# A change to a kernel

A Trainium2 kernel in raw Bass. Each change is traced through the code before it is run; then its result is given, and at the end why.

## The inputs

The reference program's inputs, by name, type and shape:

~~~text
L0_attn_x: float32 [4, 512, 256]
L0_attn_wq: float32 [256, 256]
L0_attn_bq: float32 [256]
L0_attn_wk: float32 [256, 256]
L0_attn_bk: float32 [256]
L0_attn_wv: float32 [256, 256]
L0_attn_bv: float32 [256]
L0_attn_wg: float32 [256, 256]
L0_attn_bg: float32 [256]
L0_attn_wo: float32 [256, 256]
L0_attn_bo: float32 [256]
L0_attn_gn_w: float32 [256]
L0_attn_gn_b: float32 [256]
L0_attn_gamma: float32 [16]
L0_ffn_gate_kernel: float32 [256, 8]
L0_ffn_w0_kernel: float32 [8, 256, 512]
L0_ffn_w1_kernel: float32 [8, 256, 512]
L0_ffn_wo_kernel: float32 [8, 512, 256]
L0_c: float32 [4, 256]
L0_wmod: float32 [256, 1536]
~~~

## The kernel

This version passes the check below. Parts that the changes do not touch are left out, as marked.

~~~python
from contextlib import ExitStack
import concourse.bass as bass
from concourse import mybir
F32 = mybir.dt.float32
F32R = mybir.dt.float32r
I32 = mybir.dt.int32
U32 = mybir.dt.uint32
ALU = mybir.AluOpType
ACT = mybir.ActivationFunctionType
AX = mybir.AxisListType
P = 128
B, S, D = 4, 512, 256
H, DH = 16, 16
FT = D // P
HPT = H // FT
# ... lines 16 to 29 left out
CH = 64
NCH = S // CH
PAIRS = 4
# ... lines 33 to 57 left out
class Ring:
    def __init__(self, items, banks, full, drained):
        self.place = {(b, n): i for i, (b, n, _) in enumerate(items)}
# ... lines 61 to 74 left out
def adaln_block(nc, x, wq, bq, wk, bk, wv, bv, wg, bg, wo, bo, gn_w, gn_b, gamma,
                gate_k, w0, w1, wo_e, c, wmod, out):
    ctx = ExitStack()
    with ctx:
        offset = {}
        def sb(name, shape, dt=F32):
            offset[name] = nc.sbuf_base
            return ctx.enter_context(nc.sbuf_tensor(name, shape, dt))
        def sem(name):
            return ctx.enter_context(nc.semaphore(name))
# ... lines 85 to 87 left out
        gsc_dram = nc.dram_tensor("gsc_dram", [B, 3 * D], F32, kind="Internal").ap()
        xs = sb("xs", [P, B * NC, D])
        wq_s, wk_s, wv_s, wg_s, wo_s = (sb(n, [P, FT, D]) for n in ("wq_s", "wk_s", "wv_s", "wg_s", "wo_s"))
# ... lines 91 to 98 stand in the diff
        hmask = sb("hmask", [P, HPT])
        par, bqp, blk32 = sb("par", [P, 2]), sb("bqp", [P, 2, FT]), sb("blk32", [P, 2 * DH])
        erow_i, erow = sb("erow_i", [P, E], I32), sb("erow", [P, E])
# ... lines 102 to 106 left out
        dmask = sb("dmask", [P, PAIRS, FT, 2, CH])
        qdec = sb("qdec", [P, FT, CH + 1])
        kdec = sb("kdec", [P, H])
        gch = sb("gch", [P, FT, 2 * DH, NCH - 1])
# ... lines 111 to 116 left out
        stm, state = (parts[:, u, 0:FT * 2 * DH * (NCH - 1)]
                      .rearrange("p (f d c) -> p f d c", f=FT, c=NCH - 1) for u in range(2))
        qT = parts
        kT, qd = sb("kT", [P, FT, S]), sb("qd", [P, FT, S])
        qeo = sb("qeo", [P, FT, NCH, 2, CH])
# ... lines 122 to 124 left out
        sm = sb("sm", [P, SETS, PAIRS, 2, FT, 2, CH])
# ... lines 126 to 128 left out
        gst, gmv, gav, gd, gd2, gve, grs, gA, gt, gB = (
            sb("gst", [P, FT, 2, 6]), sb("gmv", [P, FT, 2]), sb("gav", [P, FT, 2]), sb("gd", [P, FT]),
            sb("gd2", [P, FT]), sb("gve", [P, FT]), sb("grs", [P, FT]), sb("gA", [P, FT]),
            sb("gt", [P, FT]), sb("gB", [P, FT]))
# ... lines 133 to 137 left out
        wob = sb("wob", [P, FT, D])
        tmpl = z[:, :, :].rearrange("p k n -> p (k n)")[:, 0:ROW]
        modrow, msgn, mmag = (we[:, E - 2, u * D:(u + 1) * D] for u in range(3))
# ... lines 141 to 146 stand in the diff
        vd, vt, pk = sb("vd", [P, NC]), sb("vt", [P, NC]), sb("pk", [P, 2, NC])
        carry = sb("carry", [P, NC + 1, E])
        carry_early = sb("carry_early", [P, E])
# ... lines 150 to 168 left out
        w1_hi, w1_lo = half("w1_hi", [P, FT * F], "parts", 0), half("w1_lo", [P, FT * F], "kT", 0)
# ... lines 170 to 176 left out
        ps = [ctx.enter_context(nc.psum_tensor(f"ps{i}", [P, 512], F32)) for i in range(8)]
        ret = [ps[0], ps[1]]
        up_ps = [[ps[2], ps[3]], [ps[0], ps[1]]]
        down_ps = ps[6][:, 0:D]
        front = Ring(front_items(), ps[2:6], sem("front_full"), {"act": sem("front_act"), "dve": sem("front_dve")})
# ... lines 182 to 196 stand in the diff
        xn_ready, qt_ready, qd_ready, z_ready, z_done = sems(
            "xn_ready qt_ready qd_ready z_ready z_done")
        pv_done, st_masked, state_ready = sems("pv_done st_masked state_ready")
        gn_stat, gn_full, gn_dev, gn_ab, ro_ready, prod_ready = sems(
            "gn_stat gn_full gn_dev gn_ab ro_ready prod_ready")
        x2_out, x2_last, shift2, h2n_ready, h2m_ready, h2_ready, row_ready = sems(
            "x2_out x2_last shift2 h2n_ready h2m_ready h2_ready row_ready")
        vd_ready, vt_ready, msk_ready, idx_ready, scattered = sems(
            "vd_ready vt_ready msk_ready idx_ready scattered")
        pad_ready, pad_early, pad_out, tls_ready, table_pe, tab_ready = sems(
            "pad_ready pad_early pad_out tls_ready table_pe tab_ready")
        row_in = sems("row_in0 row_in1")
        rt_full, rt_dve, row_used, up0_full, up1_full, th_done, in_done, it_full, it_act, dn_full, y_done = sems(
# ... lines 210 to 216 stand in the diff
                return i // 2 + 1
            return loop_loads[0] + s // 2 + 1
# ... lines 219 to 236 left out
        def heads(ap, pairs):
            base = [list(d) for d in ap.ap]
            return bass.AP(ap.tensor, ap.offset, [base[0], [4 * DH, pairs], [3 * DH, 2], [1, DH]])
# ... lines 240 to 246 stand in the diff
            return ps[7] if b == B - 1 and name in LATER else tail.bank(b, name)
        def tail_free(b, name):
            return tail.free(b, name, 1 if b == B - 1 and name in LATER else None)
        def table_ps(rnd, name):
            return (ps[7] if rnd else tail.bank(B - 1, name))[:, D:2 * D]
        def ret_of(r, ft):
            return ret[r][:, ft * NC * CH:(ft + 1) * NC * CH].rearrange("p (t n) -> p t n", n=CH)
        def wait(eng, pair):
            if pair is not None:
                eng.wait_ge(pair[0], pair[1])
# ... lines 257 to 264 left out
        def _(sp):
            def load_x(b):
                sp.dma_start(xs[:, b * NC:(b + 1) * NC, :], x_v[b]).then_inc(x_in[b], 16)
            def load_expert(e):
                for o, w, k, n in we_v:
                    sp.dma_start(we[:, e, o:o + k * n].rearrange("p (k n) -> p k n", k=k),
                                 w[e].rearrange("(k p) n -> p k n", p=P)).then_inc(we_in, 16)
            sp.dma_start(c_s, c).then_inc(c_in, 16)
            load_x(0)
            sp.dma_start(wmod_s[:, :, 0:2 * D], wmod_v[:, :, 0:2 * D]).then_inc(wmod_in, 16)
            for s, d in ((wq_s, wq), (wk_s, wk), (wv_s, wv)):
                sp.dma_start(s[:, :, :], wk_v(d)).then_inc(w_in, 16)
            sp.dma_start(wmod_s[:, :, 2 * D:6 * D], wmod_v[:, :, 2 * D:6 * D]).then_inc(wmod_late, 16)
            sp.dma_start(wg_s[:, :, :], wk_v(wg)).then_inc(wg_in, 16)
            for b in range(1, B):
                load_x(b)
            sp.dma_start(wo_s[:, :, :], wk_v(wo)).then_inc(wo_in, 16)
            sp.dma_start(gate_s[:, :, :], wk_v(gate_k)).then_inc(wo_in, 16)
            sp.wait_ge(modrow_ready, 1)
# ... lines 284 to 287 left out
            def load_ga(b):
                sp.dma_start(ga_bc[:, b % 2, :], gsc_dram[b, 0:D].partition_broadcast(P)).then_inc(ga_in[b % 2], 16)
            def load_sbcb(b):
                sp.dma_start(sbcb[:, :], gsc_dram[b, D:3 * D].partition_broadcast(P)).then_inc(sbcb_in, 16)
# ... lines 292 to 297 left out
            def fill_gb(b):
                if b:
                    sp.wait_ge(scattered, SCATTERS * b)
                for t in range(NC):
                    sp.dma_start(h2[:, t, GB:ROW], gb_dram[b].partition_broadcast(P)).then_inc(gb_rows, 16)
# ... lines 303 to 356 left out
        def _(pool):
# ... lines 358 to 367 left out
            g.affine_select(out=blk3, in_=blk3, compare_op=ALU.is_ge, fill=0.0, base=0,
                            pattern=[[-DH, HPT], [0, DH]], channel_multiplier=1).then_inc(const_ready, 1)
            g.affine_select(out=hmask[:, :], in_=hmask[:, :], compare_op=ALU.is_ge, fill=0.0, base=0,
                            pattern=[[-DH, HPT]], channel_multiplier=1).then_inc(const_ready, 1)
            pool.wait_ge(const_ready, 4)
            g.affine_select(out=blk3, in_=blk3, compare_op=ALU.is_ge, fill=0.0, base=DH - 1,
                            pattern=[[DH, HPT], [0, DH]], channel_multiplier=-1).then_inc(const_ready, 1)
            g.affine_select(out=hmask[:, :], in_=hmask[:, :], compare_op=ALU.is_ge, fill=0.0, base=DH - 1,
                            pattern=[[DH, HPT]], channel_multiplier=-1).then_inc(const_ready, 1)
# ... lines 377 to 395 left out
            def group_power(b):
                wait(pool, tail.drains(b, "gn"))
                g.tensor_tensor(grs[:, :], gve[:, :], mhalf[:, 0:FT], ALU.pow).then_inc(grstd, 1)
            def decay_q(b, ft):
                if b == 0 and ft == 0:
                    pool.wait_ge(setup_done, 1)
                pool.wait_ge(qt_ready, FT * b + ft + 1)
                g.tensor_tensor(qd[:, ft, :].rearrange("p (c n) -> p c n", c=NCH),
                                qT[:, ft, :].rearrange("p (c n) -> p c n", c=NCH),
                                qdec[:, ft, 0:CH].unsqueeze(1).broadcast_to([P, NCH, CH]),
                                ALU.mult).then_inc(qd_ready, 1)
            def modulate(b):
# ... lines 408 to 410 left out
                g.tensor_tensor(hv, hv, sbcb[:, D:2 * D].unsqueeze(1).broadcast_to([P, NC, D]),
                                ALU.mult).then_inc(h2m_ready, 1)
                pool.wait_ge(h2m_ready, b + 1)
                g.tensor_tensor(hv, hv, sbcb[:, 0:D].unsqueeze(1).broadcast_to([P, NC, D]),
                                ALU.add).then_inc(h2_ready, 1)
            def scale_wo(b):
# ... lines 417 to 419 left out
                g.tensor_tensor(wob[:, :, :], wo_s[:, :, :], ga_bc[:, b % 2:b % 2 + 1, :].broadcast_to([P, FT, D]),
                                ALU.mult).then_inc(wob_ready, 1)
# ... lines 422 to 427 stand in the diff
                pool.wait_ge(bog_ready, b + 1)
                g.tensor_tensor(xb, xb, bog.broadcast_to([P, NC, D]), ALU.add).then_inc(x1_ready, 1)
            def scatter(b, tiles):
                if 0 in tiles:
                    settle(pool, [(idx_ready, b + 1), (row_ready, b + 1), (gb_rows, 16 * NC * (b + 1)),
# ... lines 433 to 438 left out
            pool.wait_ge(const_ready, CONSTS)
            first_scale(0)
            for b in range(B):
# ... lines 442 to 450 left out
                if b == 0:
                    for later in range(1, B):
                        first_scale(later)
                    pool.wait_ge(wo_in, 16 * 2)
# ... lines 455 to 466 left out
            def add_rows(i, s, first=False):
# ... lines 468 to 471 left out
                g.indirect_dma_start(out, bass.IndirectOffsetOnAxis(
                    ap=meta[s % 4][:, TOK - D:TOK - D + 1].bitcast(I32), axis=0), ey[s % 2], None,
                    compute_op=ALU.add).then_inc(added, 16)
# ... lines 475 to 477 left out
            pool.wait_ge(prod_ready, FT * B)
# ... lines 479 to 496 left out
        @block.scalar
        def _(act):
# ... lines 499 to 514 stand in the diff
                    act.wait_ge(tail.full, tail.filled(b - 1, "stO"))
                for t in range(NC):
                    i = NC * b + t
# ... lines 518 to 525 left out
            def queries(b):
                for ft in range(FT):
                    act.wait_ge(front.full, front.filled(b, f"q{ft}"))
                    src = front.bank(b, f"q{ft}")[:, :]
                    a.activation(qT[:, ft, :], src, ACT.Identity, bias=bq_s[:, ft:ft + 1]).then_inc(qt_ready, 1)
                    for q in range(2):
                        last = a.activation(qeo[:, ft, :, q, :], src.rearrange("p (c n) -> p c n", c=NCH),
                                            ACT.Identity, scale=par[:, q:q + 1], bias=bqp[:, q, ft:ft + 1])
                    last.then_inc(front.drained["act"], 1)
            def keys(b, ft):
                act.wait_ge(front.full, front.filled(b, f"k{ft}"))
                a.activation(kT[:, ft, :], front.bank(b, f"k{ft}")[:, :], ACT.Identity,
                             bias=bk_s[:, ft:ft + 1]).then_inc(front.drained["act"], 1)
            def gate(b, ft):
                act.wait_ge(front.full, front.filled(b, f"g{ft}"))
                a.activation(z[:, ft, :], front.bank(b, f"g{ft}")[:, :], ACT.Identity,
                             bias=bg_s[:, ft:ft + 1]).then_inc(z_ready, 1)
                a.activation(th[:, ft, :], front.bank(b, f"g{ft}")[:, :], ACT.Tanh, scale=0.5,
                             bias=bgh_s[:, ft:ft + 1]).then_inc(z_ready, 1)
                act.wait_ge(z_ready, 2 * (FT * b + ft + 1))
                act.sem_inc(front.drained["act"], 1)
            def group_normed(b):
                act.wait_ge(gn_ab, b + 1)
                for ft in range(FT):
                    for r in range(2):
                        a.activation(ro[:, ft, :].rearrange("p (t r n) -> p t r n", r=2, n=CH)[:, :, r, :],
                                     ret_of(r, ft), ACT.Identity, scale=gA[:, ft:ft + 1],
                                     bias=gB[:, ft:ft + 1]).then_inc(ro_ready, 1)
# ... lines 554 to 558 left out
            def second_normed(b):
                act.wait_ge(shift2, b + 1)
                if b:
                    act.wait_ge(scattered, SCATTERS * b)
                for t in range(NC):
                    a.activation(h2[:, t, 0:D], tile_of_x(NC * b + t), ACT.Identity, scale=rs2[:, t:t + 1],
                                 bias=nmr2[:, t:t + 1]).then_inc(h2n_ready, 1)
            def top_tanh(b):
# ... lines 567 to 573 stand in the diff
            for b in range(B):
# ... lines 575 to 601 stand in the diff
            def turn_back(i, s):
                act.wait_ge(it_full, i + 3)
                act.wait_ge(dn_full, i + 1)
                a.copy(eit[s % 2], ps[5][:, :].rearrange("p (k n) -> p k n", k=KF)).then_inc(it_act, 1)
# ... lines 606 to 609 left out
            def weights_hi(i, s, which):
                if isinstance(i, int) and i == EARLY:
                    act.wait_ge(tab_ready, 4)
                    act.wait_ge(we_in, 16 * 3 * E)
# ... lines 614 to 630 left out
            second_normed(b)
# ... lines 632 to 637 left out
        def _(dve):
            v = nc.vector
            class Chain:
                def __init__(self, s):
                    self.s, self.k = s, 0
                def inc(self, ins):
                    ins.then_inc(self.s, 1)
                    self.k += 1
                def wait(self):
                    dve.wait_ge(self.s, self.k)
                def link(self, ins):
                    self.inc(ins)
                    self.wait()
            setup, ln1, fr, tl, tb = (Chain(s) for s in (setup_chain, ln1_chain, front_chain, tail_chain, table_chain))
            setup.inc(v.memset(ones[:, :], 1.0))
            setup.inc(v.memset(siluT[:, :, :], 0.0))
            setup.inc(v.memset(zeros, 0.0))
            setup.inc(v.memset(vx[:, :, :], 0.0))
            setup.inc(v.memset(carry[:, 0, :], 0.0))
            setup.inc(v.memset(h2[:, :, COMB:GB], 0.0))
            dve.wait_ge(tanh_c, 1)
            setup.link(v.scalar_tensor_tensor(out=c_t, in0=c_t, scalar=1.0, in1=c_s,
                                              op0=ALU.add, op1=ALU.mult))
            v.tensor_scalar(c_t, c_t, 0.5, None, ALU.mult).then_inc(silu_ready, 1)
            dve.wait_ge(setup_pe, 1)
            v.tensor_copy(siluT[:, :, 0:B], ps[4][:, 0:FT * B].rearrange("p (k b) -> p k b", k=FT))\
                .then_inc(silu_ready, 1)
            def norm_moments(chain, st, mv, ve, nm, ready):
                chain.wait()
                for t in range(NC):
                    chain.inc(v.bn_aggr(mv[:, t, :], st[:, t, :]))
                chain.wait()
                v.tensor_scalar(nm, mv[:, :, 0], -1.0, None, ALU.mult).then_inc(ready, 1)
                v.tensor_scalar(ve, mv[:, :, 1], EPS, None, ALU.add).then_inc(ready, 1)
            def first_stats(b):
                dve.wait_ge(x_in[b], 16)
                for t in range(NC):
                    ln1.inc(v.bn_stats(st1[:, t, :], tile_of_x(b * NC + t)))
# ... lines 676 to 698 stand in the diff
                                               zeros, 1.0, ALU.mult, ALU.add))
            setup.inc(v.memset(gch[:, :, :, 0:1], 0.0))
            setup.wait()
            for ft in range(FT):
                setup.inc(v.tensor_copy(gch[:, ft, :, 1:NCH - 1],
                                        qdec[:, ft, CH:CH + 1].unsqueeze(2).broadcast_to([P, 2 * DH, NCH - 2])))
                setup.inc(v.tensor_tensor(kdec[:, ft * HPT:(ft + 1) * HPT].rearrange("p (j q) -> p j q", q=2),
                                          dmask[:, :, ft, :, CH - 1],
                                          gam_bc[:, ft * HPT:(ft + 1) * HPT].rearrange("p (j q) -> p j q", q=2),
                                          ALU.mult))
# ... lines 709 to 714 stand in the diff
            setup.inc(v.tensor_copy(tile_f[:, :], tile_i[:, :]))
# ... lines 716 to 722 stand in the diff
                                                  op0=ALU.mult, op1=ALU.max))
                setup.link(v.tensor_scalar(mmag, mmag, 0.25, None, ALU.max))
                setup.inc(v.tensor_scalar(modrow[64:96, :], modrow[64:96, :], 1.0, None, ALU.add))
                for p0 in (0, 96):
                    last = v.scalar_tensor_tensor(out=modrow[p0:p0 + 32, :], in0=msgn[p0:p0 + 32, :], scalar=-1.0,
                                                  in1=mmag[p0:p0 + 32, :], op0=ALU.add, op1=ALU.mult)
                    setup.inc(last)
# ... lines 730 to 736 stand in the diff
            def rows_v(b, n, t0):
                dve.wait_ge(front.full, front.filled(b, n))
                for t in range(2):
                    ins = v.tensor_tensor(heads(vx[:, t0 + t, :], H // 2),
                                          front.bank(b, n)[:, t * D:(t + 1) * D]
                                          .rearrange("p (j q d) -> p j q d", q=2, d=DH),
                                          bv_bc[:, :].rearrange("p (j q d) -> p j q d", q=2, d=DH), ALU.add)
                    if t:
                        ins.then_inc(front.drained["dve"], 1)
                    else:
                        fr.inc(ins)
            def rows_k(b):
                for n, c0 in (("kd01", 0), ("kd23", 2)):
                    dve.wait_ge(front.full, front.filled(b, n))
                    v.tensor_tensor(kd[:, c0:c0 + 2, :].rearrange("p c (h d) -> p c h d", d=DH),
                                    front.bank(b, n)[:, :].rearrange("p (c h d) -> p c h d", c=2, d=DH),
                                    kdec[:, :].unsqueeze(1).unsqueeze(3).broadcast_to([P, 2, H, DH]),
                                    ALU.mult).then_inc(front.drained["dve"], 1)
            def states(b):
                dve.wait_ge(qd_ready, FT * b + FT)
                for r, n in enumerate(("stE", "stO")):
                    dve.wait_ge(tail.full, tail.filled(b, n))
                    for ft in range(FT):
                        src = tail.bank(b, n)[:, ft * NC * 2 * DH:(ft + 1) * NC * 2 * DH]\
                            .rearrange("p (t d) -> p t d", t=NC)
                        m = NC - r
                        ins = v.tensor_tensor(stm[:, ft, :, r:NCH - 1:2].rearrange("p d t -> p t d"), src[:, 0:m, :],
                                              blk32[:, :].unsqueeze(1).broadcast_to([P, m, 2 * DH]), ALU.mult)
# ... lines 765 to 771 left out
                v.tensor_tensor_scan(flat[0], flat[1], flat[2], 0.0, ALU.mult, ALU.add).then_inc(state_ready, 1)
            def gates(b, ft):
                dve.wait_ge(z_ready, 2 * (FT * b + ft + 1))
                v.scalar_tensor_tensor(out=z[:, ft, :], in0=th[:, ft, :], scalar=1.0, in1=z[:, ft, :],
                                       op0=ALU.add, op1=ALU.mult).then_inc(z_done, 1)
            def masks(b, u):
                if u:
                    dve.wait_ge(z_done, FT * b + (1 if b == B - 1 else FT))
                for j in range(PAIRS):
                    n = f"s{u}{j}"
                    dve.wait_ge(front.full, front.filled(b, n))
                    v.tensor_tensor(sm[:, u, j, :, :, :, :].rearrange("p t f q n -> p t (f q n)"),
                                    front.bank(b, n)[:, :].rearrange("p (t m) -> p t m", t=2),
                                    dmask[:, j, :, :, :].rearrange("p f q n -> p (f q n)").unsqueeze(1)
                                    .broadcast_to([P, 2, FT * 2 * CH]),
                                    ALU.mult).then_inc(front.drained["dve"], 1)
            def group_stats(b):
                dve.wait_ge(pv_done, SETS * b + SETS)
                for ft in range(FT):
                    for r in range(2):
                        tl.inc(v.bn_stats(gst[:, ft, r, :], ret[r][:, ft * NC * CH:(ft + 1) * NC * CH]))
                tl.wait()
                tl.inc(v.bn_aggr(gmv[:, 0, :], gst[:, 0, :, :]))
                v.bn_aggr(gmv[:, 1, :], gst[:, 1, :, :]).then_inc(gn_stat, 1)
            def group_center(b):
                dve.wait_ge(gn_full, b + 1)
                gb_ = tail.bank(b, "gn")
                tl.link(v.tensor_copy(gav[:, :, :], gb_[:, 0:2 * FT].rearrange("p (k m) -> p k m", k=FT)))
                tl.link(v.tensor_tensor(gd[:, :], gmv[:, :, 0], gav[:, :, 0], ALU.subtract))
                v.tensor_tensor(gd2[:, :], gd[:, :], gd[:, :], ALU.mult).then_inc(gn_dev, 1)
            def group_variance(b):
                dve.wait_ge(tail.full, tail.filled(b, "gn"))
                v.scalar_tensor_tensor(out=gve[:, :], in0=tail.bank(b, "gn")[:, 8:8 + FT], scalar=EPS,
# ... lines 805 to 814 stand in the diff
                    dve.wait_ge(ro_ready, 2 * FT * b + 2 * ft + 2)
                    v.tensor_tensor(ro[:, ft, :], ro[:, ft, :],
                                    z[:, ft, :],
                                    ALU.mult).then_inc(prod_ready, 1)
            def attention_out(b):
                dve.wait_ge(x1_ready, b + 1)
                for n, t0 in (("wo01", 0), ("wo23", 2)):
# ... lines 822 to 824 left out
                    v.tensor_tensor(xv, xv, att, ALU.add).then_inc(tail.drained["dve"], 1)
                    wait(dve, tail.drains(b, n))
                    for t in range(t0, t0 + 2):
                        tl.inc(v.bn_stats(st2[:, t, :], tile_of_x(NC * b + t)))
                norm_moments(tl, st2, mv2, ve2[:, :], nm2[:, :], ve2_ready)
# ... lines 830 to 833 left out
            def choose_top(b):
                wait(dve, tail.drains(b, "logits"))
                for t in range(NC):
                    tl.inc(v.max(mx[:, t, :], lg[:, t, :]))
                tl.wait()
                v.tensor_tensor(vd[:, :], mx[:, :, 0], mx[:, :, 1], ALU.subtract).then_inc(vd_ready, 1)
            def choose_places(b):
                for t in range(NC):
                    tl.inc(v.max_index(ix[:, t, :], mx[:, t, :], lg[:, t, :]))
                tl.wait()
                tl.link(v.tensor_copy(ixf[:, :, :], ix[:, :, 0:TOPK]))
                for k in range(TOPK):
                    tl.inc(v.tensor_tensor(oh[:, k, :, :], erow[:, :].unsqueeze(1).broadcast_to([P, NC, E]),
                                           ixf[:, :, k:k + 1].broadcast_to([P, NC, E]), ALU.is_equal))
                tl.wait()
                v.tensor_tensor(msk[:, :, :], oh[:, 0, :, :], oh[:, 1, :, :], ALU.add).then_inc(msk_ready, 1)
            def choose_weights(b):
# ... lines 851 to 855 left out
                tl.wait()
# ... lines 857 to 859 left out
                tl.wait()
                v.tensor_tensor(h2[:, :, COMB:COMB + E], cmb[:, 0, :, :], cmb[:, 1, :, :],
                                ALU.add).then_inc(row_ready, 1)
            def places(b):
# ... lines 864 to 868 left out
                v.tensor_tensor(pos[:, :, :], rk[:, 0:NC * E].rearrange("p (t e) -> p t e", e=E),
                                carry[:, 0:NC, :], ALU.add).then_inc(tail.drained["dve"], 1)
            def rows_of_tokens(b):
# ... lines 872 to 876 left out
                tl.wait()
# ... lines 878 to 894 left out
            def tiles_before(rnd):
                table_full(rnd, 1, "counts")
                ins = v.tensor_scalar(cnti[:, :], table_ps(rnd, "counts")[0:E, 0:1], float(P - 1) * rnd, None, ALU.add)
                if rnd:
                    tb.link(ins)
                else:
                    ins.then_inc(tail.drained["dve"], 1)
                    wait(dve, tail.drains(B - 1, "counts"))
                tb.link(v.tensor_scalar(cnti[:, :], cnti[:, :], 7, None, ALU.logical_shift_right))
                tb.link(v.tensor_copy(tlf[:, :], cnti[:, :]))
                v.tensor_tensor(tls[:, :], tlf[:, :], done[:, :], ALU.subtract).then_inc(tls_ready, 1)
            def tile_columns(rnd):
# ... lines 907 to 923 left out
                tb.link(v.tensor_tensor(tab[:, 0, :], row0, ine, ALU.mult))
                v.tensor_scalar(tab[:, 1, :], ine, ecol[:, 0:1], None, ALU.mult).then_inc(tls_ready, 1)
                if not rnd:
                    tb.link(v.tensor_scalar(done[:, :], stc[:, :], -1.0, float(EARLY), ALU.mult, ALU.add))
                    tb.link(v.scalar_tensor_tensor(out=done[:, :], in0=done[:, :], scalar=0.0, in1=tls[:, :],
                                                   op0=ALU.max, op1=ALU.min))
            def table_rows(rnd):
                table_full(rnd, 3, "fold")
                if rnd:
                    tb.link(v.tensor_copy(tabi[1][:, :, 0:EARLY], tabi[0][:, :, 0:EARLY]))
                lo, hi = (EARLY, N_TILES) if rnd else (0, EARLY)
                src = table_ps(rnd, "fold")
                v.tensor_scalar(tabi[rnd][:, 0, lo:hi], src[0:1, 128 + lo:128 + hi], float(PAD_ROW), None,
                                ALU.add).then_inc(tab_ready, 1)
# ... lines 938 to 945 left out
            for b in range(B):
                p, last = b - 1, b == B - 1
                if p >= 0:
# ... lines 949 to 953 left out
                    if p >= 1:
                        rows_of_tokens(p - 1)
# ... lines 956 to 974 stand in the diff
                states(b)
                if last:
# ... lines 977 to 993 left out
            def take_rows(i, s):
                dve.wait_ge(rt_full, i + 1)
                turned = ps[4][:, 0:D].rearrange("p (k n) -> p k n", k=FT)
                if early(i):
                    v.tensor_copy(rT[s % 2], turned).then_inc(rt_dve, 1)
                else:
                    v.tensor_copy(rT_hi[s % 2], turned).then_inc(rt_hi, 1)
                    dve.wait_ge(rt_hi, i + (1 - EARLY))
                    v.tensor_tensor(rT_lo[s % 2], turned, rT_hi[s % 2].bitcast(F32), ALU.subtract).then_inc(rt_dve, 1)
                dve.wait_ge(added_ok, i + 1)
                v.tensor_copy(meta[s % 4][:, :].bitcast(I32), rows[s % 2][:, D:ROW].bitcast(I32)).then_inc(row_used, 1)
            def silu_mul(i, s):
                dve.wait_ge(th_done, i + 1)
                v.scalar_tensor_tensor(out=eth[s % 2], in0=eth[s % 2], scalar=1.0, in1=up_ps[s % 2][0][:, :],
                                       op0=ALU.add, op1=ALU.mult).then_inc(in_done, 1)
# ... lines 1009 to 1076 left out
        def _(pe):
            mm, tr = nc.tensor.matmul, nc.tensor.transpose
            pe.wait_ge(silu_ready, 1)
            pe.wait_ge(const_ready, CONSTS)
            for k in range(FT):
                last = tr(ps[4][:, k * B:(k + 1) * B], c_t[:, k * P:(k + 1) * P], ident[0:B, 0:B])
            last.then_inc(setup_pe, 1)
            pe.wait_ge(silu_ready, 2)
            pe.wait_ge(wmod_in, 16)
            def mod_columns(bank, u, at):
# ... lines 1087 to 1089 left out
                                  wmod_s[:, k, at * D + m * P:at * D + (m + 1) * P], siluT[:, k, 0:B],
                                  start=k == 0, stop=k == FT - 1)
# ... lines 1092 to 1097 stand in the diff
                    if ft == 0:
                        pe.wait_ge(xn_ready, NC * b + NC)
                    wait(pe, front.free(b, n))
                    for t in range(NC):
                        last = tr(front.bank(b, n)[:, t * P:(t + 1) * P], xn[:, t, ft * P:(ft + 1) * P], ident[:, :])
# ... lines 1103 to 1110 left out
            def rows_k(b):
                wait(pe, front.drains(b, "k1"))
                for n, c0 in (("kd01", 0), ("kd23", 2)):
                    wait(pe, front.free(b, n))
                    for c in range(2):
                        for ft in range(FT):
                            last = tr(front.bank(b, n)[:, c * D + ft * P:c * D + (ft + 1) * P],
                                      kT[:, ft, (c0 + c) * P:(c0 + c + 1) * P], ident[:, :])
                    last.then_inc(front.full, 1)
            def rows_v(b, n, t0):
                wait(pe, front.free(b, n))
                for t in range(2):
                    for k in range(FT):
                        last = mm(front.bank(b, n)[:, t * D:(t + 1) * D], hT[:, k, (t0 + t) * P:(t0 + t + 1) * P],
                                  wv_s[:, k, :], start=k == 0, stop=k == FT - 1)
                last.then_inc(front.full, 1)
            def state_parts(b):
                wait(pe, front.drains(b, "kd23"))
                wait(pe, front.drains(b, "v23"))
                for n in ("stE", "stO"):
                    wait(pe, tail_free(b, n))
                for t in range(NC):
                    for ft in range(FT):
                        for r in range(2 if t < NC - 1 else 1):
                            for j in range(PAIRS):
                                at = (ft * NC + t) * 2 * DH
                                last = mm(tail.bank(b, "stO" if r else "stE")[32 * j:32 * j + 32, at:at + 2 * DH],
                                          kd[CH * r:CH * r + CH, t, ft * P + 32 * j:ft * P + 32 * j + 32],
                                          heads(vx[CH * r:CH * r + CH, t, ft * D + 64 * j:ft * D + 64 * j + 64], 1),
                                          start=True, stop=True, skip_group_check=True)
                last.then_inc(tail.full, 2)
# ... lines 1142 to 1157 left out
            def from_states(b):
# ... lines 1159 to 1162 left out
                else:
                    pe.wait_ge(modrow_ready, 1)
                    pe.wait_ge(mod2_ready, 2)
# ... lines 1166 to 1173 left out
            def values(b, u):
                wait(pe, front.drains(b, f"s{u}{PAIRS - 1}"))
                for t in range(2):
                    for i in range(FT):
                        for q in range(2):
                            for r in range(2):
                                ft = (i + r) % FT
                                c, tb = 4 * u + 2 * t + r, 2 * u + t
                                at = (ft * NC + tb) * CH
                                for j in range(PAIRS):
                                    v0 = ft * D + 64 * j + 32 * q
                                    last = mm(ret[r][32 * j:32 * j + 32, at:at + CH],
                                              vx[CH * r:CH * r + CH, tb, v0:v0 + 32],
                                              sm[CH * r:CH * r + CH, u, j, t, ft, q, :],
                                              start=False, stop=q == 1, skip_group_check=True)
                last.then_inc(pv_done, 1)
# ... lines 1190 to 1198 left out
            def out_rows(b):
                pe.wait_ge(wob_ready, b + 1)
                pe.wait_ge(prod_ready, FT * b + FT)
                for n, t0 in (("wo01", 0), ("wo23", 2)):
                    wait(pe, tail_free(b, n))
                    for t in range(2):
                        for k in range(FT):
                            last = mm(tail.bank(b, n)[:, t * D:(t + 1) * D], ro[:, k, (t0 + t) * P:(t0 + t + 1) * P],
                                      wob[:, k, :], start=k == 0, stop=k == FT - 1)
                    last.then_inc(tail.full, 1)
            def turn_h2(b, tiles=range(FT)):
                pe.wait_ge(h2n_ready, NC * b + NC)
                for ft in tiles:
                    n = f"h2T{ft}"
                    wait(pe, tail_free(b, n))
                    for t in range(NC):
                        last = tr(tail_bank(b, n)[:, t * P:(t + 1) * P], h2[:, t, ft * P:(ft + 1) * P], ident[:, :])
                    last.then_inc(tail.full, 1)
# ... lines 1217 to 1230 left out
            def counts(rnd):
                if rnd:
                    pe.wait_ge(pad_ready, 1)
                    dst, full = table_ps(1, "counts"), table_pe
                else:
                    pe.wait_ge(pad_early, 1)
                    wait(pe, tail_free(B - 1, "counts"))
                    dst, full = table_ps(0, "counts"), tail.full
                rows_so_far = carry[:, 0, :] if rnd else carry_early[:, :]
                mm(dst[0:E, 0:1], rows_so_far, ident[:, 0:1], start=True, stop=True).then_inc(full, 1)
# ... lines 1241 to 1257 left out
            def turn_rows(i, s):
# ... lines 1259 to 1261 left out
                for k in range(FT):
                    last = tr(ps[4][:, k * P:(k + 1) * P], rows[s % 2][:, k * P:(k + 1) * P], ident[:, :])
                last.then_inc(rt_full, 1)
            def mod_rows():
                pe.wait_ge(wmod_late, 16)
# ... lines 1267 to 1271 left out
                last.then_inc(setup_pe, 1)
            turn_x(0)
            pe.wait_ge(w_in, 16 * 3)
            for b in range(B):
                p, final = b - 1, b == B - 1
                wait(pe, front.drains(b, "hT1"))
# ... lines 1278 to 1283 stand in the diff
                if p >= 0:
                    average(p)
                project(b, "k", wk_s, 0)
                if p >= 0:
                    average_dev(p)
                project(b, "k", wk_s, 1)
# ... lines 1290 to 1299 stand in the diff
                    mod_columns(ret[1], 0, 3)
# ... lines 1301 to 1325 stand in the diff
                    pe.wait_ge(tab_ready, 2)
                    wait(pe, front.drains(b, f"s1{PAIRS - 1}"))
                    turn_rows(0, 0)
                values(b, 1)
# ... lines 1330 to 1347 left out
            def turn_hidden(i, s):
                pe.wait_ge(in_done, 2 * i + 6)
                pe.wait_ge(it_act, i + 1)
                for k in range(KF):
                    last = tr(ps[5][:, k * P:(k + 1) * P], ein[s % 2][:, k * P:(k + 1) * P], ident[:, :])
# ... lines 1353 to 1392 left out
            pe.wait_ge(we_in, 16 * 3 * E)
# ... lines 1394 to 1429 left out
~~~

## The check

Each version is built for the chip and then run in the instruction-level simulator with its race detector on. The run must end, and the outputs must be finite and agree with the reference within bounds. A version can fail by a data race, a semaphore race, a deadlock, NaN or inf, wrong values, a read of memory that it has not written, or a refusal by the build. The simulator fills memory that was never written with NaN and refuses most reads of bytes that still belong to an earlier tile. The race detector takes semaphore waits and drains, with what follows from them, as order. Queue order serves between TensorE's matmuls and transposes, except in the row-tile case below; on another engine it does not order a compute instruction's write after an earlier compute instruction's read, whatever the distance. It also counts as data races, when nothing orders them, two engines on one PSUM bank and 32-partition quadrant, reads included; two matmuls from different row tiles of one tiling mode into one bank and quadrant; and two Pool instructions in which different Q7 cores both read or both write the same 16 partitions, the cores being counted from each operand's start partition. A wait on an engine's compute instruction covers its earlier compute instructions. Most reads of SBUF or PSUM bytes last written under another tensor's name are refused, padding included.

## Change 1, to the kernel above

~~~diff
--- before.py
+++ after.py
@@ -91,8 +91,9 @@
         gate_s = sb("gate_s", [P, FT, E])
         we = sb("we", [P, E, WE])
         wmod_s = we[:, E - 1, :].rearrange("p (k n) -> p k n", k=FT)
-        bq_s, bk_s, bg_s, bgh_s, gnw_s, gnb_s, gcol = (
-            sb(n, [P, FT]) for n in ("bq_s", "bk_s", "bg_s", "bgh_s", "gnw_s", "gnb_s", "gcol"))
+        vcol = sb("vcol", [P, 5, FT])
+        bq_s, bk_s, bg_s, gnw_s, gnb_s = (vcol[:, u, :] for u in range(5))
+        bgh_s, gcol, gsel = sb("bgh_s", [P, FT]), sb("gcol", [P, FT]), sb("gsel", [P, FT, HPT])
         bv_bc, bo_bc = sb("bv_bc", [P, D]), sb("bo_bc", [P, D])
         gam_bc = sb("gam_bc", [P, H])
         ident, tri, ones, blkavg = (sb(n, [P, P]) for n in ("ident", "tri", "ones", "blkavg"))
@@ -141,6 +142,7 @@
         siluT = we[:, E - 2, 3 * D:3 * D + FT * 32].rearrange("p (k b) -> p k b", k=FT)
         zeros, idch = h2[:, 0, 0:CH], h2[:, 1, 0:CH]
         c_s, c_t = kT[0:B, 0, 0:D], kT[0:B, 1, 0:D]
+        vrow = kT[:, 0, D:D + P]
         lg, mx, ix = sb("lg", [P, NC, E]), sb("mx", [P, NC, 8]), sb("ix", [P, NC, 8], U32)
         ixf, oh, msk, cmb = (sb("ixf", [P, NC, 2]), sb("oh", [P, 2, NC, E]), sb("msk", [P, NC, E]),
                              sb("cmb", [P, 2, NC, E]))
@@ -182,15 +184,15 @@
         tail = Ring(tail_items(), ps[6:8], sem("tail_full"), {"act": sem("tail_act"), "dve": sem("tail_dve")})
         def sems(names):
             return [sem(n) for n in names.split()]
-        c_in, wmod_in, wmod_late, bq_in, decay_in, small_in, w_in, wg_in, wo_in, we_in, gb_rows = sems(
-            "c_in wmod_in wmod_late bq_in decay_in small_in w_in wg_in wo_in we_in gb_rows")
+        c_in, wmod_in, wmod_late, vec_in, gam_in, bv_in, bo_in, w_in, wg_in, wo_in, we_in, gb_rows = sems(
+            "c_in wmod_in wmod_late vec_in gam_in bv_in bo_in w_in wg_in wo_in we_in gb_rows")
         ga_in, sbcb_in = sems("ga_in0 ga_in1"), sem("sbcb_in")
         x_in = sems("x_in0 x_in1 x_in2 x_in3")
         const_zero, const_ready, tmpl_ready, dve_const = sems("const_zero const_ready tmpl_ready dve_const")
         setup_chain, ln1_chain, front_chain, tail_chain, table_chain = sems(
             "setup_chain ln1_chain front_chain tail_chain table_chain")
-        tanh_c, silu_ready, setup_pe, modT_ready, modrow_ready, bgh_ready, setup_done, par_ready, mod2_ready = sems(
-            "tanh_c silu_ready setup_pe modT_ready modrow_ready bgh_ready setup_done par_ready mod2_ready")
+        tanh_c, silu_ready, vec_ready, setup_pe, modT_ready, modrow_ready, bgh_ready, setup_done, par_ready, mod2_ready = sems(
+            "tanh_c silu_ready vec_ready setup_pe modT_ready modrow_ready bgh_ready setup_done par_ready mod2_ready")
         gb_out, gsc_out, tmpl_out, tmpl_zero = sems("gb_out gsc_out tmpl_out tmpl_zero")
         wob_ready, bog_ready, x1_ready = sems("wob_ready bog_ready x1_ready")
         ve1_ready, rstd1, shift1, ve2_ready, rstd2, grstd = sems("ve1_ready rstd1 shift1 ve2_ready rstd2 grstd")
@@ -210,7 +212,7 @@
             "rt_full rt_dve row_used up0_full up1_full th_done in_done it_full it_act dn_full y_done")
         added, added_ok, pool_passed, act_passed = sems("added added_ok pool_passed act_passed")
         rt_hi, w_hi_ready, w_lo_ready = sem("rt_hi"), sems("w0_hi_ready w1_hi_ready"), sems("w0_lo_ready w1_lo_ready")
-        SMALL, DECAYS, CONSTS = 16 * 6, 16 * 3, 12
+        VECS, CONSTS = 16 * 5, 12
         SCATTERS = 16 * TOPK * NC
         def row_loads(i, s):
             if isinstance(i, int):
@@ -240,7 +242,6 @@
         x_v = x.rearrange("b (t p) d -> b p t d", p=P)
         out_v = out[0:NTOK, :].rearrange("(b t p) d -> b p t d", p=P, t=NC)
         wk_v = lambda w: w.rearrange("(k p) n -> p k n", p=P)
-        col = lambda v: v.rearrange("(k p) -> p k", p=P)
         wmod_v = wk_v(wmod)
         we_v = [(0, w0, FT, F), (FT * F, w1, FT, F), (2 * FT * F, wo_e, KF, D)]
         def tail_bank(b, name):
@@ -422,6 +423,8 @@
             def add_bias(b):
                 bog = ga_bc[:, b % 2:b % 2 + 1, :]
                 pool.wait_ge(wob_ready, b + 1)
+                if b == 0:
+                    pool.wait_ge(bo_in, 16)
                 g.tensor_tensor(bog, bog, bo_bc[:, :].unsqueeze(1), ALU.mult).then_inc(bog_ready, 1)
                 xb = xs[:, NC * b:NC * b + NC, :]
                 pool.wait_ge(xn_ready, NC * b + NC)
@@ -499,16 +502,10 @@
             a = nc.scalar
             act.wait_ge(c_in, 16)
             a.activation(c_t, c_s, ACT.Tanh, scale=0.5).then_inc(tanh_c, 1)
-            act.dma_start(bq_s[:, :], col(bq)).then_inc(bq_in, 16)
-            act.dma_start(gam_bc[:, :], gamma.partition_broadcast(P)).then_inc(decay_in, 16)
-            for ft in range(FT):
-                act.dma_start(gcol[:, ft:ft + 1], gamma[ft * HPT:(ft + 1) * HPT].unsqueeze(1).unsqueeze(2)
-                              .broadcast_to([HPT, DH, 1])).then_inc(decay_in, 16)
-            def small_loads():
-                for s, v in ((bk_s, bk), (bg_s, bg), (gnw_s, gn_w), (gnb_s, gn_b)):
-                    act.dma_start(s[:, :], col(v)).then_inc(small_in, 16)
-                act.dma_start(bv_bc[:, :], bv.partition_broadcast(P)).then_inc(small_in, 16)
-                act.dma_start(bo_bc[:, :], bo.partition_broadcast(P)).then_inc(small_in, 16)
+            act.dma_start(gam_bc[:, :], gamma.partition_broadcast(P)).then_inc(gam_in, 16)
+            for u, d in enumerate((bq, bk, bg, gn_w, gn_b)):
+                act.dma_start(vrow[FT * u:FT * u + FT, :], d.rearrange("(k p) -> k p", p=P)).then_inc(vec_in, 16)
+            act.dma_start(bv_bc[:, :], bv.partition_broadcast(P)).then_inc(bv_in, 16)
             def normed(b):
                 act.wait_ge(shift1, b + 1)
                 if b:
@@ -567,7 +564,7 @@
                 act.wait_ge(vd_ready, b + 1)
                 a.activation(vt[:, :], vd[:, :], ACT.Tanh, scale=0.5).then_inc(vt_ready, 1)
             normed(0)
-            small_loads()
+            act.dma_start(bo_bc[:, :], bo.partition_broadcast(P)).then_inc(bo_in, 16)
             act.wait_ge(modT_ready, 2)
             features(0)
             act.wait_ge(par_ready, 3)
@@ -575,27 +572,27 @@
                 p, final = b - 1, b == B - 1
                 queries(b)
                 if b == 0:
-                    act.wait_ge(small_in, SMALL)
-                    a.mul(bgh_s[:, :], bg_s[:, :], 0.5).then_inc(bgh_ready, 1)
+                    a.mul(bgh_s[:, :], bg_s, 0.5).then_inc(bgh_ready, 1)
                     act.wait_ge(bgh_ready, 1)
                 keys(b, 0)
+                keys(b, 1)
                 if p >= 0:
                     group_normed(p)
-                keys(b, 1)
-                if p >= 0:
-                    second_normed(p)
+                    act.wait_ge(prod_ready, FT * p + FT)
                 gate(b, 0)
                 if not final:
                     gate(b, 1)
+                if p >= 0:
+                    second_normed(p)
+                if not final:
                     normed(b + 1)
                 if p >= 0:
                     if p == 0:
                         act.wait_ge(mod2_ready, 2)
                     h2_features(p)
+                    top_tanh(p)
                 if not final:
                     features(b + 1)
-                if p >= 0:
-                    top_tanh(p)
             b = B - 1
             gate(b, 1)
             act.sem_inc(it_act, 1)
@@ -676,23 +673,32 @@
                 i = slice(b * NC, (b + 1) * NC)
                 norm_moments(ln1, st1, mv1[:, i, :], ve1[:, i], nm1[:, i], ve1_ready)
             first_stats(0)
-            dve.wait_ge(decay_in, DECAYS)
+            dve.wait_ge(gam_in, 16)
             dve.wait_ge(const_ready, CONSTS)
             setup.link(v.tensor_tensor(idch, ident[:, 0:CH], ident[:, CH:2 * CH], ALU.add))
-            for h in range(H):
-                ft, j, q = h // HPT, h % HPT // 2, h % 2
-                setup.inc(v.tensor_tensor_scan(dmask[:, j, ft, q, :], gam_bc[:, h:h + 1].to_broadcast([P, CH]),
-                                               idch, 0.0, ALU.mult, ALU.add))
-            dve.wait_ge(bq_in, 16)
-            v.tensor_reduce(par[:, :], hmask[:, :].rearrange("p (j q) -> p q j", q=2), AX.X, ALU.add)\
-                .then_inc(par_ready, 1)
-            dve.wait_ge(par_ready, 1)
-            for q in range(2):
-                v.tensor_scalar(bqp[:, q, :], bq_s[:, :], par[:, q:q + 1], None, ALU.mult).then_inc(par_ready, 1)
+            def decay_masks(heads_of):
+                for h in heads_of:
+                    ft, j, q = h // HPT, h % HPT // 2, h % 2
+                    setup.inc(v.tensor_tensor_scan(dmask[:, j, ft, q, :], gam_bc[:, h:h + 1].to_broadcast([P, CH]),
+                                                   idch, 0.0, ALU.mult, ALU.add))
+            decay_masks(range(HPT))
             dve.wait_ge(setup_pe, 2)
             mod_ps = ps[5][:, 0:2 * FT * B].rearrange("p (u k b) -> p u k b", u=2, b=B)
             v.tensor_copy(saT, mod_ps[:, 0, :, :]).then_inc(modT_ready, 1)
             v.tensor_scalar(ca1T, mod_ps[:, 1, :, :], 1.0, None, ALU.add).then_inc(modT_ready, 1)
+            dve.wait_ge(setup_pe, 3)
+            v.tensor_copy(vcol[:, :, :], ps[7][:, 0:5 * FT].rearrange("p (u k) -> p u k", k=FT))\
+                .then_inc(vec_ready, 1)
+            v.tensor_reduce(par[:, :], hmask[:, :].rearrange("p (j q) -> p q j", q=2), AX.X, ALU.add)\
+                .then_inc(par_ready, 1)
+            dve.wait_ge(vec_ready, 1)
+            dve.wait_ge(par_ready, 1)
+            for q in range(2):
+                v.tensor_scalar(bqp[:, q, :], bq_s, par[:, q:q + 1], None, ALU.mult).then_inc(par_ready, 1)
+            decay_masks(range(HPT, H))
+            setup.link(v.tensor_tensor(gsel[:, :, :], gam_bc[:, :].rearrange("p (f j) -> p f j", j=HPT),
+                                       hmask[:, :].unsqueeze(1).broadcast_to([P, FT, HPT]), ALU.mult))
+            setup.link(v.tensor_reduce(gcol[:, :], gsel[:, :, :], AX.X, ALU.add))
             for ft in range(FT):
                 setup.inc(v.memset(qdec[:, ft, 0:1], 1.0))
                 setup.inc(v.tensor_tensor_scan(qdec[:, ft, 1:CH + 1], gcol[:, ft:ft + 1].to_broadcast([P, CH]),
@@ -709,6 +715,7 @@
             setup.inc(v.tensor_copy(blk32[:, :].rearrange("p (q d) -> p q d", q=2),
                                     par[:, :].unsqueeze(2).broadcast_to([P, 2, DH])))
             setup.inc(v.tensor_scalar(blkavg[:, :], blkavg[:, :], 1.0 / DH, None, ALU.mult))
+            setup.inc(v.tensor_scalar(gnb_s, gnb_s, 0.5, None, ALU.mult))
             setup.inc(v.tensor_copy(erow[:, :], erow_i[:, :]))
             setup.inc(v.tensor_copy(ebase[:, :], ebase_i[:, :]))
             setup.inc(v.tensor_copy(ecol[:, :], ecol_i[:, :]))
@@ -716,7 +723,7 @@
             setup.wait()
             dve.sem_inc(setup_done, 1)
             def modulation_rows():
-                dve.wait_ge(setup_pe, 3)
+                dve.wait_ge(setup_pe, 4)
                 setup.link(v.tensor_copy(modrow, ret[0][:, 0:D]))
                 setup.inc(v.tensor_scalar(msgn, modrow, 0.0, 2.0, ALU.is_ge, ALU.mult))
                 setup.link(v.scalar_tensor_tensor(out=mmag, in0=modrow, scalar=-1.0, in1=modrow,
@@ -730,7 +737,7 @@
                 setup.wait()
                 v.tensor_copy(gve[:, :], ones[:, 0:FT]).then_inc(modrow_ready, 1)
             def modulation_columns():
-                dve.wait_ge(setup_pe, 4)
+                dve.wait_ge(setup_pe, 5)
                 mod_ps = ret[1][:, 0:2 * FT * B].rearrange("p (u k b) -> p u k b", u=2, b=B)
                 v.tensor_copy(sbT, mod_ps[:, 0, :, :]).then_inc(mod2_ready, 1)
                 v.tensor_scalar(cb1T, mod_ps[:, 1, :, :], 1.0, None, ALU.add).then_inc(mod2_ready, 1)
@@ -805,10 +812,10 @@
                                        in1=gav[:, :, 1], op0=ALU.add, op1=ALU.add).then_inc(tail.drained["dve"], 1)
             def group_scale(b):
                 dve.wait_ge(grstd, b + 1)
-                tl.link(v.scalar_tensor_tensor(out=gA[:, :], in0=grs[:, :], scalar=0.5, in1=gnw_s[:, :],
+                tl.link(v.scalar_tensor_tensor(out=gA[:, :], in0=grs[:, :], scalar=0.5, in1=gnw_s,
                                                op0=ALU.mult, op1=ALU.mult))
                 tl.link(v.tensor_tensor(gt[:, :], gav[:, :, 0], gA[:, :], ALU.mult))
-                v.tensor_tensor(gB[:, :], gnb_s[:, :], gt[:, :], ALU.subtract).then_inc(gn_ab, 1)
+                v.tensor_tensor(gB[:, :], gnb_s, gt[:, :], ALU.subtract).then_inc(gn_ab, 1)
             def gated(b):
                 dve.wait_ge(z_done, FT * b + FT)
                 for ft in range(FT):
@@ -956,19 +963,19 @@
                     if last:
                         tiles_of_experts(0)
                     group_scale(p)
-                    gated(p)
                 if b == 0:
                     modulation_rows()
-                    dve.wait_ge(small_in, SMALL)
-                    setup.link(v.tensor_scalar(gnb_s[:, :], gnb_s[:, :], 0.5, None, ALU.mult))
+                    dve.wait_ge(bv_in, 16)
                 rows_v(b, "v01", 0)
+                if p >= 0:
+                    gated(p)
+                rows_k(b)
+                rows_v(b, "v23", 2)
+                fr.wait()
                 if p >= 0:
                     attention_out(p)
                 if last:
                     tiles_before(0)
-                rows_k(b)
-                rows_v(b, "v23", 2)
-                fr.wait()
                 if b == 0:
                     modulation_columns()
                     first_stats(1)
@@ -1092,6 +1099,8 @@
                 return last
             mod_columns(ps[5], 0, 0)
             mod_columns(ps[5], 1, 1).then_inc(setup_pe, 1)
+            pe.wait_ge(vec_in, VECS)
+            tr(ps[7][:, 0:5 * FT], vrow[0:5 * FT, :], ident[0:5 * FT, 0:5 * FT]).then_inc(setup_pe, 1)
             def turn_x(b):
                 for ft in range(FT):
                     n = f"hT{ft}"
@@ -1278,6 +1287,7 @@
                 project(b, "q", wq_s, 0)
                 if b == 0:
                     pe.wait_ge(modT_ready, 2)
+                    pe.wait_ge(vec_ready, 1)
                 project(b, "q", wq_s, 1)
                 if p >= 1:
                     rank(p - 1)
@@ -1290,10 +1300,6 @@
                 if b == 0:
                     mod_rows()
                 rows_v(b, "v01", 0)
-                if p >= 0:
-                    out_rows(p)
-                if final:
-                    counts(0)
                 rows_k(b)
                 rows_v(b, "v23", 2)
                 if b == 0:
@@ -1301,25 +1307,29 @@
                     mod_columns(ret[1], 1, 4).then_inc(setup_pe, 1)
                     pe.wait_ge(wg_in, 16)
                 project(b, "g", wg_s, 0)
+                if p >= 0:
+                    out_rows(p)
+                if final:
+                    counts(0)
                 if b == 0:
                     pe.wait_ge(setup_done, 1)
                     pe.wait_ge(wo_in, 16 * 2)
-                state_parts(b)
                 if not final:
                     project(b, "g", wg_s, 1)
+                state_parts(b)
                 scores(b, 0, range(PAIRS))
                 if final:
                     firsts(0)
                 from_states(b)
                 if final:
                     fold(0)
-                if p >= 0:
-                    turn_h2(p)
                 scores(b, 1, (0, 1))
                 scores(b, 1, (2, 3))
                 if p >= 0:
+                    turn_h2(p)
+                values(b, 0)
+                if p >= 0:
                     router(p)
-                values(b, 0)
                 if not final:
                     turn_x(b + 1)
                 else:
~~~

### Trace

1. Hunks, in order.
   - Five bias columns become views of `vcol` [P,5,2]; `bgh_s` and `gcol` are kept, and `gsel` [P,2,8] is new.
   - `vrow = kT[:, 0, D:D + P]` is new.
   - Semaphores `bq_in`, `decay_in`, `small_in` go; `vec_in`, `gam_in`, `bv_in`, `bo_in`, `vec_ready` come. `VECS` = 80. `col` goes.
   - Pool `add_bias(0)` waits on `bo_in`.
   - ACT issues gamma, five row loads and bv at once, and bo after `normed(0)`.
   - ACT loop: both `keys` come before `group_normed`; a `prod_ready` wait is new; gates come before `second_normed`; `top_tanh` comes before `features`.
   - DVE setup: masks are split in two, a copy from `ps[7]` is added, `gcol` is computed from `gsel`, and `gnb_s` is halved early. `setup_pe` waits become 4 and 5.
   - DVE loop: `gated` follows v01; `attention_out` and `tiles_before` follow v23.
   - PE: a transpose into `ps[7]`; a `vec_ready` wait; `out_rows` and `counts` follow g0; `state_parts` follows g1; `turn_h2` follows scores 1; `router` follows `values(b, 0)`.

2. Values in `vcol`. Row 2u+k of `vrow` receives d[128k : 128k+128]. `tr(ps[7][:, 0:5 * FT], vrow[0:5 * FT, :], ident[0:5 * FT, 0:5 * FT])` has a [10,128] input, a [10,10] identity and a [128,10] output. The copy with `k=FT` gives `vcol[p,u,k]` = d[128k+p], which is what `col` loaded. The order bq, bk, bg, gn_w, gn_b matches the unpacking.

3. Are the bytes of `vrow` written and free? Columns 256..383 of kT plane 0 do not meet `c_s` or `c_t` (columns 0..255). Partitions 0..9 are all loaded. PE waits `vec_in` 80, which is 5 × 16, the full sum and not a partial count. The name underneath is kT throughout. `keys(0,0)` overwrites it only after `front.full` for k0, which PE raises after the transpose.

4. `ps[7]`. Could PE refill it under the DVE read? PE waits `vec_ready` 1 before q1, and the first tail fill comes later. The transpose reads `ident` after `const_ready`. No other engine touches the bank yet.

5. `setup_pe` counts. c transpose 1, `mod_columns` 2, vector transpose 3, `mod_rows` 4, late columns 5. DVE waits 1, 2, 3, 4, 5 in that order, and all increments come from PE in order. Both moved waits were renumbered.

6. Readers of `vcol`. ACT waits `par_ready` 3 before `queries(0)`. Increments 2 and 3 come from the `bqp` instructions, after `dve.wait_ge(vec_ready, 1)`. This also orders the reads of `bk_s` and `bg_s`, so dropping `small_in` leaves no hole there. The halved `gnb_s` is written in setup before `setup.wait()`, it is halved once, and its bytes are apart from those ACT reads.

7. `gcol`. `gam_bc` viewed as f, j with j=8, times `hmask[p,j]` (one where p//16 = j), summed over j, gives gamma[8f + p//16]. Partition 37, f=1: head 10, the same as the old load. Each link waits before the next read. `dmask` for heads 8..15 is written before the `setup.wait()` that precedes `kdec`.

8. Remaining loads. `bv_bc` is read only in `rows_v`, after `dve.wait_ge(bv_in, 16)`. `bo_bc` is read in `add_bias`, after `pool.wait_ge(bo_in, 16)` at b=0. `gam_bc` is read after `gam_in`. The new SBUF tensors are a few dozen bytes, so no space question arises.

9. Do the rings still match? Front fills: v01, kd01, kd23, v23, g0, g1, s0x, s1x, the same as before. Tail fills: wo01, wo23, counts, stE/stO, firsts/fold, h2T, logits, also the same. DVE tail drains keep wo01, wo23, counts, then states. ACT front drains keep q0, q1, k0, k1, g0, g1. Moves crossed only between rings, so `filled` and `free` numbers hold.

10. z and th. Gates used to sit behind `second_normed`, hence behind `shift2`. Does `gate(b,0)` now overwrite z(p) while `gated(p)` reads it? The new `act.wait_ge(prod_ready, FT * p + FT)` closes it: at b=1 it needs 2, the two products of p=0. The th reads in `gates(p)` precede those products on DVE.

11. Deadlock, trip b=1. ACT stops at `prod_ready` 2. DVE must do `group_scale(0)`, `rows_v` v01 and `gated(0)`. v01 needs the q0 bank, drained by `queries`, already done. `gated` needs `ro_ready`, issued by ACT just before the wait. Then kd01, kd23 and v23 need q1, k0 and k1 drained, all done. PE fills g0, then `out_rows(0)` needs the same products and Pool's `wob`. DVE reaches `attention_out(0)` after v23, which PE filled before `out_rows`. PE then fills g1, and ACT drains it before `second_normed(0)`. No cycle.

12. Last trip, b=3. `counts(0)` follows `out_rows(2)`; DVE runs `attention_out(2)`, then `tiles_before(0)`. `state_parts` waits on tail drains that DVE gives in that order. g1 is absent from the loop on both PE and ACT.

13. Later `turn_h2` and `router`. Could DVE wait for logits before draining what `values(b,0)` needs? The old code already put all of `scores(b, 1, ...)` before `router`, and those need s00..s03 drained, so masks 0 must precede logits on DVE. `decay_q(b)` must likewise precede `modulate(p)`, since `turn_h2` already followed `from_states`.

14. `top_tanh(p)` before `features(b+1)`. It needs `vd_ready` for p, from `choose_top(p)` after `router(p)`. PE issues `router(p)` before `turn_x(b+1)`, so PE does not block it. Where DVE calls `choose_top` lies in left-out lines and stays open.

15. Return banks and ro. `from_states(b)` overwrites ps0/ps1 after `out_rows(p)` waited `prod_ready`, which follows the ACT reads. `group_normed(p)` rewrites ro after `gn_ab`, reached through PE's `average(p)`, later than `out_rows(p-1)`. Kd and z and th of `gate(b,0)` may now be written before `out_rows(p)` reads ro. Whether ro shares bytes with kd or th is in left-out lines, and no printed line shows sharing.

16. Weighing. No printed line shows a fault. The riskiest new access is ACT's `gate(b,0)` write of z ahead of `second_normed(p)`, closed by `act.wait_ge(prod_ready, FT * p + FT)`. Next is the `ps[7]` transpose, closed by the two `vec_ready` waits. The remainder is hidden aliasing and the place of `choose_top`. The forecast is that the version should pass.

Verdict before the run: it passes the check (chance of passing: 80 in 100).

### Result

The version passed the check. It also gave the right result on a Trainium2 chip.

## Why change 1 passed

A near version failed with a data race:

~~~text
PsumBankConflict: PSUM bank conflict (core 0): PE WRITE(ps4) and the earlier DVE READ(ps4) both use PSUM bank 4, partitions 0-31, and nothing orders them: the earlier instruction is DVE instruction #31 and engine PE is only synchronized with DVE instructions through #30.
Prior Instruction I-1816 : DVE TensorCopy wait:S[setup_pe]>=3 out=[dt.float32@vcol_set:[[10, 128], [1, 10]]] in=[dt.float32@ps4_set+8:[[512, 128], [1, 10]]]  update:S[vec_ready]++1
[cut]
~~~

From that version to this one:

~~~diff
--- before.py
+++ after.py
@@ -688,5 +688,5 @@
             v.tensor_scalar(ca1T, mod_ps[:, 1, :, :], 1.0, None, ALU.add).then_inc(modT_ready, 1)
             dve.wait_ge(setup_pe, 3)
-            v.tensor_copy(vcol[:, :, :], ps[4][:, FT * B:FT * B + 5 * FT].rearrange("p (u k) -> p u k", k=FT))\
+            v.tensor_copy(vcol[:, :, :], ps[7][:, 0:5 * FT].rearrange("p (u k) -> p u k", k=FT))\
                 .then_inc(vec_ready, 1)
             v.tensor_reduce(par[:, :], hmask[:, :].rearrange("p (j q) -> p q j", q=2), AX.X, ALU.add)\
@@ -1101,5 +1101,5 @@
             mod_columns(ps[5], 1, 1).then_inc(setup_pe, 1)
             pe.wait_ge(vec_in, VECS)
-            tr(ps[4][:, FT * B:FT * B + 5 * FT], vrow[0:5 * FT, :], ident[0:5 * FT, 0:5 * FT]).then_inc(setup_pe, 1)
+            tr(ps[7][:, 0:5 * FT], vrow[0:5 * FT, :], ident[0:5 * FT, 0:5 * FT]).then_inc(setup_pe, 1)
             def turn_x(b):
                 for ft in range(FT):
~~~

The easiest place to break was the PSUM bank that carries the transposed bias rows. PE writes it, DVE copies it to `vcol`, and PE's next write there must come after that copy.

In the near version the transpose went to `ps[4]`. The message gives a PE write to ps4 and DVE's earlier `vcol` copy in bank 4, partitions 0-31, with PE synchronized only through DVE #30. The blamed copy is #31. The PE writer is cut off; likely it is the first `q` projection, as the first front fills run hT0, hT1, q0 over `ps[2:6]` (item list not printed). PE waits there on `front.drains(b, "hT1")`. ACT makes that drain after `act.wait_ge(modT_ready, 2)`, so it likely covers DVE only up to the `ca1T` instruction. `pe.wait_ge(vec_ready, 1)` comes after that projection.

This version uses `ps[7]`, a tail bank. The printed PE code issues its first tail fill, `state_parts(0)`, well after that wait, so the same wait now stands before reuse. The deciding rule, that PE and another engine may not touch one bank and quadrant unordered, comes from the message and from the Trainium skill's PSUM page.

The trace in hindsight. The forecast was right. Step 4 decided it: `vec_ready` is waited on before q1, and the first tail fill comes later. Step 16 is loose: "closed by the two `vec_ready` waits". Of the two, only `pe.wait_ge(vec_ready, 1)` guards the bank; the DVE wait orders the `vcol` write before `bqp`. Step 8 says the new tensors are "a few dozen bytes"; per partition `vcol` is 40 and `gsel` 64, so 104, with net growth 64 before padding. The other printed counts hold: 80 for `VECS`, 5 for `setup_pe`, 2 for `prod_ready`. Steps 9, 11 and 13 rested partly on the unprinted ring items and Pool order. The pass settles, for the checker, the doubts left open in steps 14 and 15, the place of `choose_top` and possible sharing of `ro`.

To carry over. When a setup step borrows a PSUM bank from a ring, find the first later PE write to that bank and check that PE's wait on the reader's semaphore stands before it. Of another engine's work, a drain wait through a third engine covers only what that third engine's own waits had covered.
